# A change to a kernel

A Trainium2 kernel in raw Bass. Each change is traced through the code before it is run; then its result is given, and at the end why.

## The inputs

From the reference program:

~~~python
kernel_name = 'mk_xattn_seq_d4_seqx_r4_3a11d9'
~~~

The reference program's inputs, by name, type and shape:

~~~text
x: float32 [8, 112, 512]
ctx_1024: float32 [8, 375, 256]
pos_1xS: int32 [1, 112]
mask_BxS_ik0: int32 [8, 112]
mask_BxS2_bk0: bool [8, 375]
L0_xattn_ln_in_w: float32 [512]
L0_xattn_ln_post_attn_w: float32 [512]
L0_xattn_ln_post_cross_w: float32 [512]
L0_xattn_v_qkv: float32 [512, 1536]
L0_xattn_l_qkv: float32 [512, 1536]
L0_xattn_v_dense: float32 [512, 512]
L0_xattn_l_dense: float32 [512, 512]
L0_xattn_cq_w: float32 [512, 256]
L0_xattn_ckv_w: float32 [256, 512]
L0_xattn_cdense_w: float32 [256, 512]
L0_xattn_v_gate: float32 [512, 1376]
L0_xattn_v_up: float32 [512, 1376]
L0_xattn_v_down: float32 [1376, 512]
L0_xattn_l_gate: float32 [512, 1376]
L0_xattn_l_up: float32 [512, 1376]
L0_xattn_l_down: float32 [1376, 512]
L1_xattn_ln_q_g: float32 [512]
L1_xattn_ln_q_b: float32 [512]
L1_xattn_Wq: float32 [512, 1024]
L1_xattn_Wkv: float32 [256, 2048]
L1_xattn_Wo: float32 [1024, 512]
L1_xattn_attn_gate: float32 [1]
L1_xattn_ln_ff_g: float32 [512]
L1_xattn_ln_ff_b: float32 [512]
L1_xattn_W1: float32 [512, 2048]
L1_xattn_W2: float32 [2048, 512]
L1_xattn_ff_gate: float32 [1]
L2_xattn_W_mem: float32 [512, 256]
L2_xattn_W_gate: float32 [512, 1024]
L2_xattn_b_gate: float32 [512]
L2_xattn_norm_w: float32 [512]
L3_xattn_ln_q_g: float32 [512]
L3_xattn_ln_q_b: float32 [512]
L3_xattn_Wq: float32 [512, 1024]
L3_xattn_Wkv: float32 [256, 2048]
L3_xattn_Wo: float32 [1024, 512]
L3_xattn_attn_gate: float32 [1]
L3_xattn_ln_ff_g: float32 [512]
L3_xattn_ln_ff_b: float32 [512]
L3_xattn_W1: float32 [512, 2048]
L3_xattn_W2: float32 [2048, 512]
L3_xattn_ff_gate: float32 [1]
~~~

## The kernel

This version passes the check below. Parts that the changes do not touch are left out, as marked.

~~~python
from contextlib import ExitStack
import concourse.bass as bass
from concourse import mybir
F32 = mybir.dt.float32
F32R = mybir.dt.float32r
U8 = mybir.dt.uint8
I32 = mybir.dt.int32
ALU = mybir.AluOpType
ACT = mybir.ActivationFunctionType
AX_X = mybir.AxisListType.X
P = 128
SCRATCH = 1024
B, S, D = 8, 112, 512
T = B * S
HALF = T // 2
BPH = B // 2
KD = D // P
S2, CC, KEYS = 375, 256, 125
KC = CC // P
CH = S2 // KEYS
NH = 16
ITILES = 11
INNER = 1024
FF = 2048
BLOCKS = 8
SLOT = BLOCKS * P
RAW_RING = 3
RING = 4
BIG = 3.4028234663852886e38
LAG = 2
NPROB = 6
NMASK = 4
NTURN = 5
POOL = 3
STORED = [("qk", 8), ("v", 4), ("dense", 4), ("kv0", 1), ("cq", 1), ("cdense", 1), ("gu", 22), ("down", 11),
          ("kv1", 4), ("Wq1", 4), ("Wo1", 4), ("kv3", 4), ("ff1", 16), ("mem", 1), ("memT", 1), ("gate", 4),
          ("Wq3", 4), ("Wo3", 4), ("ff3", 16)]
STORED0 = {}
N_STORED = 0
for _name, _n in STORED:
    STORED0[_name] = N_STORED
    N_STORED += _n
PLAIN = {"mem", "memT", "gate"}
ETILES = 2 * ITILES
def mlp_chunks():
    out = []
    for i in range(ETILES):
        out.append(("gu", i))
        if i % 2:
            out.append(("down", i // 2))
    return out
def uses(name):
    n = dict(STORED)[name]
    if name == "gu":
        return [(half, m, c) for half in range(2) for m, c in mlp_chunks()]
    if name in ("ff1", "ff3", "gate"):
        return [(half, name, c) for half in range(2) for c in range(n)]
    return [(0, name, c) for c in range(n)]
def batches(kind, *bs):
    return [(0, kind, b) for b in bs]
def per_batch(L):
    out = []
    for b in range(2, B):
        out += [(0, f"q{L}", 2 * b - 2), (0, f"ctx{L}", b), (0, f"q{L}", 2 * b - 1)]
    return out + batches(f"q{L}", 2 * B - 2, 2 * B - 1)
def with_kv1(chunks):
    out = list(chunks)
    for c, u in enumerate(uses("kv1")):
        out.insert(out.index((1, "gu", 4 + 4 * c)), u)
    return out
WORK = (uses("qk") + uses("v") + batches("ctx0", 0, 1) + uses("dense") + uses("kv0") + uses("cq") + batches("mcross", 0, 1) +
        [u for b in range(2, B) for u in ((0, "ctx0", b), (0, "mcross", b))] + uses("cdense") + with_kv1(uses("gu")) +
        batches("ctx1", 0, 1) + uses("Wq1") + batches("q1", 0, 1) + uses("Wo1") + per_batch(1) + uses("kv3") +
        uses("ff1") + uses("mem") + uses("memT") + uses("gate") +
        batches("ctx3", 0, 1) + uses("Wq3") + batches("q3", 0, 1) + uses("Wo3") + per_batch(3) + uses("ff3"))
MASKINGS = ("mcross",)
USES = [u for u in WORK if u[1] not in ("q1", "q3") + MASKINGS]
USES_OF = {name: uses(name) for name in ("kv0", "kv1", "kv3")}
USE_NO = {u: n for n, u in enumerate(USES)}
SPLITS = [u for u in WORK if u[1] not in PLAIN and u[1] not in MASKINGS]
SPLIT_NO = {u: n for n, u in enumerate(SPLITS)}
RING_USES = [u for u in SPLITS if u[1][:2] not in ("kv", "ct", "q1", "q3")]
RING_NO = {u: n for n, u in enumerate(RING_USES)}
VECS = ["L0_xattn_ln_in_w", "L0_xattn_ln_post_cross_w", "L0_xattn_ln_post_attn_w",
        "L1_xattn_ln_q_g", "L1_xattn_ln_q_b", "L1_xattn_ln_ff_g", "L1_xattn_ln_ff_b",
        "L2_xattn_norm_w", "L2_xattn_b_gate",
        "L3_xattn_ln_q_g", "L3_xattn_ln_q_b", "L3_xattn_ln_ff_g", "L3_xattn_ln_ff_b"]
C_ID, C_MEAN, C_ROT, C_COS, C_SIN, C_CAUSAL, C_POS, C_EVEN, C_ODD, C_H4, C_H8, C_END = (
    0, 128, 256, 384, 512, 640, 752, 753, 754, 755, 759, 767)
NORMS = [("rms", "L0_xattn_ln_in_w", None, 1e-6), ("rms", "L0_xattn_ln_post_cross_w", None, 1e-6),
         ("rms", "L0_xattn_ln_post_attn_w", None, 1e-6),
         ("ln", "L1_xattn_ln_q_g", "L1_xattn_ln_q_b", 1e-5), ("ln", "L1_xattn_ln_ff_g", "L1_xattn_ln_ff_b", 1e-5),
         ("rms", "L2_xattn_norm_w", None, 1e-6),
         ("ln", "L3_xattn_ln_q_g", "L3_xattn_ln_q_b", 1e-5), ("ln", "L3_xattn_ln_ff_g", "L3_xattn_ln_ff_b", 1e-5)]
S_PART = {"s": range(KD), "s0": range(2), "s1": range(2, KD)}
LATE = (1, 2)
X_PART = {"x": range(KD), "x0": range(1), "x1": range(1, 2), "x2": range(2, 3), "x3": range(3, KD)}
class PoolPlan:
    def __init__(self):
        self.n = 0
        self.count = {"act": 0, "dve": 0}
        self.tiles = {}
        self.order = []
        self.bank = []
        self.banks = list(range(POOL))
        self.last = {}
    def use(self, banks):
        self.banks = list(banks)
    def add(self, key, who):
        self.count[who] += 1
        self.bank.append(self.banks[0])
        self.banks = self.banks[1:] + self.banks[:1]
        self.tiles[key] = (self.n, who, self.count[who])
        self.order.append((who, self.count[who]))
        self.n += 1
        return self.n - 1
class Attention:
    def __init__(self, name, nh, nk, group, outgroup, mask, k_heads, v_heads, sem):
        self.name, self.nh, self.nk, self.group, self.outgroup, self.mask = name, nh, nk, group, outgroup, mask
        self.chunks = 1 if nk <= P else CH
        self.kw = nk // self.chunks
        self.steps = B * nh
        self.k_heads, self.v_heads = k_heads, v_heads
        self.k_slots = 3 if mask == "keys" else 2
# ... lines 125 to 140 left out
def build(nc, xT, ctxF, ctxK, kmask, tt, ttT, pos, walls, vecs, gates, consts, outT):
    ctx = ExitStack()
    with ctx:
        place = [SCRATCH + 128]
        def at(name, shape, dt, offset):
            return nc.alloc_sbuf_tensor_at(name, shape, dt, offset=offset)
        def sb(name, shape, dt=F32):
            size = 1 if dt == U8 else 4
            for d in shape[1:]:
                size *= d
            offset = place[0]
            place[0] += -(-size // 32) * 32
            return at(name, shape, dt, offset)
        def sem(name):
            return ctx.enter_context(nc.semaphore(name))
# ... lines 156 to 210 left out
        kk2 = sb("kk2", [P, 2, 376], F32R)
        cst = sb("cst", [P, C_END])
        vec = sb("vec", [P, len(VECS), KD])
        cosT = sb("cosT", [P, S])
# ... lines 215 to 240 left out
        psum = ctx.enter_context(nc.psum_tensor("psum", [P, 8, 512], F32))
        def pool_bank(n):
            return psum[:, plan.bank[n], :]
        def s_bank(a, s):
            return psum[0:S, (3, 4, 1, 2)[s % a.s_banks], :]
        def t_bank(g):
            return psum[:, 5 + g % 2, :]
        pv_bank = psum[:, 7, :]
        ident = cst[:, C_ID:C_ID + P]
        mean_w = cst[:, C_MEAN:C_MEAN + P]
        rot_w = cst[:, C_ROT:C_ROT + P]
        causal = cst[0:S, C_CAUSAL:C_CAUSAL + S]
        raw_in = [sem(f"raw_in{i}") for i in range(RAW_RING)]
        split_h = sem("split_h")
# ... lines 255 to 282 left out
        chain = sem("chain")
# ... lines 284 to 293 left out
        centred = sem("centred")
        att_self = Attention("self", NH, S, 4, 4, "causal", 0, 0, sem)
        att_c0 = Attention("cross0", NH, S2, 1, 8, None, 8, 16, sem)
        att_1 = Attention("cross1", NH, S2, 1, 4, "keys", 2, 4, sem)
        att_2 = Attention("memory", 1, S2, 1, 1, None, 0, 0, sem)
        att_3 = Attention("cross3", NH, S2, 1, 4, "keys", 2, 4, sem)
        ATT = {"0": att_c0, "1": att_1, "3": att_3}
# ... lines 301 to 308 left out
        def norm_done(eng, nn, half, k=KD - 1):
            eng.wait_ge(normed, turn_of[nn, half] * KD + k + 1)
        def tile_done(eng, key):
            _, who, count = plan.tiles[key]
            eng.wait_ge(emptied[who], count)
        def hcols(half):
            return slice(half * HALF, (half + 1) * HALF)
        def bcols(b):
            return slice(b * S, (b + 1) * S)
        def by_half(ms, mpc, hooks):
            seq = []
            for half in range(2):
                for m in range(ms):
                    seq.append(("tile", half, m, m // mpc))
                    seq += hooks.get((half, m), [])
            return seq
        def qk_order(hooks):
            seq = []
            for group in range(2):
                for half in range(2):
                    for m in range(4 * group, 4 * group + 4):
                        seq.append(("tile", half, m, m))
                        seq += hooks.get((group, half, m), [])
            return seq
        def spread(nn, half, first):
            at_ = dict(s0=3, s1=4, v=5, r=6, f0=7, f1=8, f2=9, f3=10, f4=11)
            if NORMS[nn][0] == "ln":
                at_.update(a=1, m=2)
            at_ = dict(sorted(at_.items(), key=lambda e: e[1]))
            return parts(nn, half, **{p: (first, m) for p, m in at_.items()})
        def parts(nn, half, **at_):
            out = {}
            for p, key in at_.items():
                out.setdefault(key, []).append(("norm", nn, half, p))
            return out
        def both(*hooks):
            out = {}
            for h in hooks:
                for key, v in h.items():
                    out[key] = out.get(key, []) + v
            return out
        SEQ = {
            "qk": [("norm", 0, 0, "s"), ("norm", 0, 0, "v"), ("table",), ("norm", 0, 0, "f")] + qk_order(parts(0, 1, s=(0, 0, 0), v=(0, 0, 1), f=(0, 0, 1))),
            "dense": by_half(4, 1, parts(1, 0, x=(0, 3), v=(1, 1), f=(1, 2))),
            "cq": [("norm", 1, 1, "x")] + by_half(2, 2, parts(1, 1, v=(0, 1), f=(0, 1))),
# ... lines 354 to 373 left out
        MLPS = ["mlp", "ff1", "ff3"]
        HIDDEN = {"mlp": ETILES, "ff1": 16, "ff3": 16}
        hid0 = {"mlp": 0, "ff1": 2 * ETILES, "ff3": 2 * ETILES + 32}
        def hid_no(name, half, m):
            return hid0[name] + half * HIDDEN[name] + m
        def mlp_out(name, half):
            return (MLPS.index(name) * 2 + half) * KD
        X_OF_NORM = {1: "dense", 2: "cdense", 3: "mlp", 4: "Wo1", 7: "Wo3"}
        def x_ready(eng, nn, half, k):
# ... lines 383 to 394 left out
        def x_whole(eng, nn, half):
            if nn == 0:
                x_ready(eng, nn, half, 0)
            else:
                x_ready(eng, nn, half, KD - 1)
        def norm_src(nn):
            return fused if nn == 5 else x
        RAW = [("qk",) + it[1:3] for it in SEQ["qk"] if it[0] == "tile"]
        def projected(a, s):
            if not a.k_heads:
                return []
            first = {att_c0: -4}.get(a, 1)
            second = {att_c0: -1}.get(a, 2)
            if s == -1:
                return [("K", i, 0) for i in range(a.k_slots - 1)] + ([("V", 0, 0), ("V", 0, 1)] if second < 0 else [])
            out = []
            if s % a.k_heads == 0:
                out.append(("K", s // a.k_heads + a.k_slots - 1, 0))
            for part, shift in enumerate((first, second)):
                if (s - shift) % a.v_heads == 0:
                    out.append(("V", (s - shift) // a.v_heads, part))
            return [u for u in out if u[1] < a.steps // (a.k_heads if u[0] == "K" else a.v_heads)]
        def keys_of(a, i):
            return kk[:, i % a.k_slots] if i % a.k_slots < 2 else kk2
        def head_of(a, s):
            h = s % a.nh
            return h // 8 * 8 + (0, 2, 4, 6, 1, 3, 5, 7)[h % 8] if a is att_c0 else h
        block = ctx.enter_context(nc.Block())
        @block.tensor
        def _(pe):
            def begin_tile(key, who):
                n = plan.add(key, who)
                bank_free(plan.bank[n])
                plan.last[plan.bank[n]] = n
                return n
            def bank_free(bank):
                if bank in plan.last:
                    w, count = plan.order[plan.last[bank]]
                    pe.wait_ge(emptied[w], count)
            def product(out, pairs):
                for i, (lhsT, rhs) in enumerate(pairs):
                    last = nc.tensor.matmul(out, lhsT, rhs, start=(i == 0), stop=(i == len(pairs) - 1))
                return last
            def product3(out, quads):
                n = len(quads)
                for i, (ah, al, bh, bl) in enumerate(quads):
                    nc.tensor.matmul(out, ah, bh, start=(i == 0), stop=False)
                    nc.tensor.matmul(out, ah, bl, start=False, stop=False)
                    last = nc.tensor.matmul(out, al, bh, start=False, stop=(i == n - 1))
                return last
            def product3_early(out, quads, nn, half):
                n = len(quads)
                for i, (ah, al, bh, bl) in enumerate(quads):
                    pe.wait_ge(nhigh, split_turn[nn, half] * KD + i + 1)
                    nc.tensor.matmul(out, ah, bh, start=(i == 0), stop=False)
                    nc.tensor.matmul(out, al, bh, start=False, stop=False)
                for i, (ah, al, bh, bl) in enumerate(quads):
                    norm_done(pe, nn, half, i)
                    last = nc.tensor.matmul(out, ah, bl, start=False, stop=(i == n - 1))
                return last
            def chunk(name, c, use=0):
                u = (use, name, c)
                if name in PLAIN:
                    n = USE_NO[u]
                    pe.wait_ge(raw_in[n % RAW_RING], 16 * (n // RAW_RING + 1))
                    return raw[:, n % RAW_RING, :]
                n = RING_NO[u]
                pe.wait_ge(split_l, SPLIT_NO[u] + 1)
                return wh[:, n % RING, :], wl[:, n % RING, :]
            def norm_part(nn, half, part):
                kind = NORMS[nn][0]
                if part == "m":
                    n = begin_tile(("mean", nn, half), "dve")
                    pe.wait_ge(summed_up, sum_no[nn, half, "m"])
                    nc.tensor.matmul(pool_bank(n)[:, 0:HALF], mean_w, total[:, :], start=True, stop=True)\
                        .then_inc(tile_ready, 1)
                elif part == "v":
                    n = begin_tile(("var", nn, half), "act")
                    pe.wait_ge(summed_up, sum_no[nn, half, "v"])
                    nc.tensor.matmul(pool_bank(n)[:, 0:HALF], mean_w, total[:, :], start=True, stop=True)\
                        .then_inc(tile_ready, 1)
            qk_seen = [0]
            def tables():
                pe.wait_ge(onehot_done, 1)
                for i, c in enumerate((C_COS, C_SIN)):
                    n = begin_tile(("table", i), "act")
                    nc.tensor.matmul(pool_bank(n)[:, 0:S], cst[0:S, c:c + P], onehot[:, :],
                                     start=True, stop=True).then_inc(tile_ready, 1)
            def stage(name, rhs_of, nblocks, who, mpc, ready=None, nn=None, items=None, only=None):
                seq = SEQ[name]
                first_of = {}
                for j, it in enumerate(seq):
                    if it[0] == "tile":
                        first_of.setdefault(it[1], j)
                key = (lambda it: (it[1], it[3])) if name == "gate" else (lambda it: (0, it[3]))
                last_use = {key(it): j for j, it in enumerate(seq) if it[0] == "tile"}
                for j in items or range(len(seq)):
                    it = seq[j]
                    if it[0] == "norm":
                        norm_part(*it[1:])
                        continue
                    if it[0] == "table":
                        tables()
                        continue
                    _, half, m, c = it
                    use, _c = key(it)
                    w = chunk(name, c, use)
                    first = first_of[half] == j
                    if ready and (first or name in PLAIN):
                        ready(half, m)
                    for e in range(len(who)) if only is None else [only]:
                        n = begin_tile((name, half, m, e) if len(who) > 1 else (name, half, m), who[e])
                        out = pool_bank(n)[:, 0:HALF]
                        base = ((m % mpc) * len(who) + e) * nblocks
                        blk = [slice((base + i) * P, (base + i + 1) * P) for i in range(nblocks)]
                        if name in PLAIN:
                            last = product(out, [(w[:, blk[i]], rhs_of(half, i)) for i in range(nblocks)])
                        else:
                            quads = [(w[0][:, blk[i]], w[1][:, blk[i]], *rhs_of(half, i)) for i in range(nblocks)]
                            if nn is not None and first and e == 0:
                                last = product3_early(out, quads, nn, half)
                            else:
                                last = product3(out, quads)
                        last.then_inc(tile_ready, 1)
                    if name == "qk":
                        if qk_seen[0] >= 1:
                            rotate(qk_seen[0] - 1)
                        qk_seen[0] += 1
                    if last_use[key(it)] == j and only in (None, len(who) - 1):
                        chunk_last[(use, name, c)] = (tile_ready, plan.n)
            def mlp(name, nn):
                nt = HIDDEN[name]
                def down(half, i):
                    g = hid_no(name, half, i)
                    if name == "mlp":
                        u = (half, "down", i // 2)
                        base = (i % 2) * KD
                        done_with = i % 2 == 1
                    else:
                        u = (half, name, i)
                        base = KD
                        done_with = True
                    w = chunk(u[1], u[2], u[0])
                    if i == 0 and mlp_out(name, half):
# ... lines 539 to 541 left out
                    for m in range(KD):
                        blk = slice((base + m) * P, (base + m + 1) * P)
                        out = psum[:, 4 + m, 0:HALF]
                        nc.tensor.matmul(out, w[0][:, blk], ah, start=(i == 0), stop=False)
                        nc.tensor.matmul(out, w[0][:, blk], al, start=False, stop=False)
                        last = nc.tensor.matmul(out, w[1][:, blk], ah, start=False, stop=(i == nt - 1))
                    last.then_inc(acc_step, 1)
                    if done_with:
                        chunk_last[u] = (acc_step, g + 1)
                items = SEQ[name]
                for j, it in enumerate(items):
# ... lines 553 to 555 left out
                    _, half, m, _c = it
                    w = chunk("gu" if name == "mlp" else name, m, half)
                    src = [(nh_[:, k, hcols(half)], nl_[:, k, hcols(half)]) for k in range(KD)]
                    for e in range(2 if name == "mlp" else 1):
# ... lines 560 to 567 left out
                    if name == "mlp":
                        chunk_last[(half, "gu", m)] = (tile_ready, plan.n)
                    if m >= 1:
                        down(half, m - 1)
                    if m == nt - 1:
                        down(half, m)
            def project(a, kind, i, part):
# ... lines 575 to 577 left out
                L = a.name[-1]
# ... lines 579 to 597 left out
            def scores(a, s):
                b, h = s // a.nh, s % a.nh
                if h == 0:
                    if a is att_self:
                        pe.wait_ge(rope_done, 16)
                    elif a is att_2:
                        pe.wait_ge(ctx2_in[b % 2], 16 * (b // 2 + 1))
                        tile_done(pe, ("mem", 1, 1))
                    elif a is att_c0:
                        pe.wait_ge(laid_out, b + 1)
                if a.mask == "keys" and s % 8 == 0:
                    pe.wait_ge(split_l, SPLIT_NO[0, "q" + a.name[-1], s // 8] + 1)
                if a.k_heads and s % a.k_heads == 0:
                    tile_done(pe, (a.name, "K", s // a.k_heads, 0))
                if a is att_2:
                    if s >= 2:
                        pe.wait_ge(a.exped, s - 1)
                    product(s_bank(a, s)[:, 0:a.nk], [(hw[:, k, bcols(b)], ctxb[:, b % 2, k, 0:S2]) for k in range(KC)])\
                        .then_inc(a.scored, 1)
                    return
                if s >= a.s_banks:
                    if a is att_c0:
                        pe.wait_ge(a.exped, s - a.s_banks + 2)
                    else:
                        pe.wait_ge(a.maxed, s)
                elif a is att_c0:
                    for bank in (3, 4) if s == 0 else (1, 2, 5, 6, 7):
                        bank_free(bank)
                wide = a.nk + a.nk % 2
                passes = [(0, 0), (0, 1), (1, 0)] if a.k_heads else [(0, 0)]
                for n, (i, j) in enumerate(passes):
                    for t in (s, s + 1):
                        h = head_of(a, t)
                        if a is att_self:
                            rows = slice(32 * (h % 4), 32 * (h % 4) + 32)
                            q, k = qT[rows, h // 4, bcols(b)], kT[rows, h // 4, bcols(b)]
                        elif a is att_c0:
                            rows = slice(32 * (h % 8 // 2), 32 * (h % 8 // 2) + 32)
                            q, k = qmx[rows, b % 2, i, h // 8, h % 2, :], keys_of(a, s // 8)[rows, j, :]
                        else:
                            rows = slice(64 * (h % 2), 64 * (h % 2) + 64)
                            q, k = (qd, ql)[i][rows, s // 8 % 2, h // 2 % 4, :], keys_of(a, s // 2)[rows, j, :]
                        last = nc.tensor.matmul(s_bank(a, t)[:, 0:wide], q, k, start=(n == 0), stop=(n == len(passes) - 1))
                        if n == len(passes) - 1:
                            last.then_inc(a.scored, 1)
            def turn(a, s):
                g = s // a.group
                pe.wait_ge(a.exped if a is att_c0 else a.scaled, s + 1)
                if g >= 2 and s % a.group == 0:
                    pe.wait_ge(a.probs_out, g - 1)
                for c in range(a.chunks):
                    o = (s % a.group + c) * S
                    last = nc.tensor.transpose(t_bank(g)[0:a.kw, o:o + S],
                                               probs[s % NPROB][:, c * a.kw:(c + 1) * a.kw], ident[0:S, 0:S])
                last.then_inc(a.turned, 1)
            def weigh(a, u):
                s0 = u * a.quad
                b, h0 = s0 // a.nh, s0 % a.nh
                p = s0 // a.outgroup
                pe.wait_ge(a.probs_out, (u + 1) * a.quad // a.group)
                if a is att_self and h0 == 0:
                    tile_done(pe, ("vproj", b, 1))
                if a.v_heads and s0 % a.v_heads == 0:
                    tile_done(pe, (a.name, "V", s0 // a.v_heads, 1))
                if s0 % a.outgroup == 0 and p >= 1:
                    pe.wait_ge(a.out, p)
                if a is att_c0:
                    pe.wait_ge(a.recip, u + 1)
                    nc.tensor.transpose(pv_bank[:, (2 + u % 2) * S:(3 + u % 2) * S],
                                        rexp[:, u % 2].rearrange("p h n -> p (h n)"), ident[0:S, 0:S])
                if a is att_2:
                    pe.wait_ge(ctxt_in[b % 4], 16 * (b // 4 + 1))
                    pT = probsT[s0 % NTURN]
                    for e in range(KC):
                        last = product(pv_bank[:, e * S:(e + 1) * S],
                                       [(ctxt[0:KEYS, b % 4, c * CC + e * P:c * CC + (e + 1) * P], pT[0:KEYS, c * S:(c + 1) * S])
                                        for c in range(CH)])
                    last.then_inc(a.summed, 1)
                    return
                if a is att_self:
                    pT = probsT[u % NTURN]
                    for j in range(4):
                        h = h0 + j
                        last = nc.tensor.matmul(pv_bank[32 * j:32 * j + 32, 0:S], vS[:, b, 32 * h:32 * h + 32],
                                                pT[0:S, j * S:(j + 1) * S], start=True, stop=True)
                    last.then_inc(a.summed, 1)
                    return
                for pair in ((0, 1, 2, 3),) if a is att_c0 else ((0, 1), (2, 3)):
                    for c in range(CH):
                        for i in pair:
                            h = head_of(a, s0 + i)
                            pT = probsT[(s0 + i) % NTURN][0:KEYS, c * S:(c + 1) * S]
                            if a is att_c0:
                                o, w, ov, col = 32 * (h // 2 % 4), 32, 32 * (h // 2), h % 2
                            else:
                                o, w, ov, col = 64 * (h % 2), 64, 64 * (h % 4), h // 2 % 2
                            slot = s0 // a.v_heads % 2
                            last = nc.tensor.matmul(pv_bank[o:o + w, col * S:(col + 1) * S],
                                                    v1[0:KEYS, slot, c, ov:ov + w], pT,
                                                    start=(c == 0), stop=(c == CH - 1))
                last.then_inc(a.summed, 1)
            def values(b, e, k):
                if k == 0:
                    begin_tile(("vproj", b, e), ("act", "dve")[e])
                n = plan.n - 1
                h_, l_ = chunk("v", 2 * e + k // 2)
                cols = slice((k % 2) * D, (k % 2) * D + D)
                out = pool_bank(n)[0:S, :]
                high, low = nh_[:, k, bcols(b)], nl_[:, k, bcols(b)]
                nc.tensor.matmul(out, high, h_[:, cols], start=(k == 0), stop=False)
                nc.tensor.matmul(out, high, l_[:, cols], start=False, stop=False)
                last = nc.tensor.matmul(out, low, h_[:, cols], start=False, stop=(k == KD - 1))
                if k == KD - 1:
                    last.then_inc(tile_ready, 1)
                    if b == B - 1:
                        for c in (2 * e, 2 * e + 1):
                            chunk_last[(0, "v", c)] = (tile_ready, plan.n)
            def attention(a):
                pairs, wide = a.steps // a.pair, a.quad // a.pair
                for n in range(pairs + LAG + 2):
                    heads = range(a.pair * n, a.pair * n + a.pair)
                    if n < pairs:
                        scores(a, heads[0])
                        for s in heads:
                            for unit in projected(a, s):
                                project(a, *unit)
                            if a is att_self and s % 2 == 0 and s // NH + 1 < B:
                                values(s // NH + 1, s % NH // 8, s % 8 // 2)
                        if a is att_self and n >= pairs - 8:
                            i = n - (pairs - 8)
                            dense(items=[i // 2], only=i % 2)
                    if 0 <= n - LAG < pairs:
                        for s in heads:
                            turn(a, s - LAG * a.pair)
                    w = n - LAG - 1
                    if 0 <= w < pairs and w % wide == wide - 1:
                        weigh(a, w // wide)
            pe.wait_ge(cst_in, 16)
            def nhl(half, i):
                return nh_[:, i, hcols(half)], nl_[:, i, hcols(half)]
            def rotate(i):
                pe.wait_ge(raw_qk, i + 1)
                n = begin_tile(("rot", i), "dve")
                nc.tensor.matmul(pool_bank(n)[:, 0:HALF], rot_w, scr[:, i % 2, :],
                                 start=True, stop=True).then_inc(tile_ready, 1)
            def dense(items, only=None):
                stage("dense", nhl, KD, ("dve", "dve"), 1, items=items, only=only,
                      ready=lambda half, m: pe.wait_ge(att_self.out, att_self.steps // 8 * (half + 1)))
            stage("qk", nhl, KD, ("dve", "dve"), 1, nn=0)
            rotate(len(RAW) - 1)
            for e in range(2):
                for k in range(KD):
                    values(0, e, k)
            attention(att_self)
            pe.wait_ge(att_self.out, att_self.steps // 4)
            plan.use(range(8))
            dense(items=range(4, len(SEQ["dense"])))
            for unit in projected(att_c0, -1):
                project(att_c0, *unit)
            stage("cq", nhl, KD, ("dve",), 2, nn=1)
            plan.use([0])
            attention(att_c0)
            pe.wait_ge(att_c0.exped, att_c0.steps)
            plan.use(range(POOL + 1))
            stage("cdense", nhl, KC, ("dve",), 4, ready=lambda half, m: pe.wait_ge(att_c0.out, att_c0.steps // 16 * (half + 1)))
            mlp("mlp", 2)
            plan.use(range(POOL))
            bank_free(POOL)
            for L, a, nq, nf in ((1, att_1, 3, 4), (3, att_3, 6, 7)):
                for unit in projected(a, -1):
                    project(a, *unit)
                stage(f"Wq{L}", nhl, KD, ("act",), 2, nn=nq)
                attention(a)
                stage(f"Wo{L}", lambda half, i: (oh8[:, i, hcols(half)], ol8[:, i, hcols(half)]), 8, ("dve",), 1,
                      ready=lambda half, m, a=a: pe.wait_ge(a.out, a.steps // a.outgroup // 2 * (half + 1)))
                mlp(f"ff{L}", nf)
                if L == 1:
                    stage("mem", lambda half, i: x[:, i, hcols(half)], KD, ("act",), 2,
                          ready=lambda half, m: pe.wait_ge(acc_used, mlp_out("ff1", half) + KD))
                    attention(att_2)
                    stage("memT", lambda half, i: pc[:, i, hcols(half)], KC, ("act",), 4,
                          ready=lambda half, m: pe.wait_ge(att_2.out, B))
# ... lines 780 to 782 left out
        def _(act):
            given = [0]
            def empty(key):
                n, who, count = plan.tiles[key]
                given[0] += 1
                assert who == "act" and count == given[0]
                act.wait_ge(tile_ready, n + 1)
                return pool_bank(n)
            def norm_part(nn, half, part):
                kind, wname, bname, e = NORMS[nn]
                if part in X_PART:
                    x_whole(act, nn, half)
                    act.wait_ge(vec_in, 16)
                    for k in X_PART[part]:
                        i = turn_of[nn, half] * KD + k
                        nc.scalar.activation(nh_[:, k, hcols(half)], x[:, k, hcols(half)], ACT.Copy,
                                             scale=vec[:, VECS.index(wname), k:k + 1]).then_inc(nhigh, 1)
                        if i >= 2:
                            act.wait_ge(sq_used, i - 1)
# ... lines 802 to 821 left out
                elif part[0] == "f" and nn != 5 and nn not in LATE:
                    for k in range(KD) if part == "f" else [int(part[1])]:
# ... lines 824 to 826 left out
                        if kind == "ln":
                            ins = nc.scalar.activation(nh_[:, k, hcols(half)], xc[:, k, :], ACT.Identity,
                                                       bias=vec[:, VECS.index(bname), k:k + 1])
                        else:
                            ins = nc.scalar.copy(nh_[:, k, hcols(half)], xc[:, k, :])
                        ins.then_inc(nhigh, 1)
            def stage(name, each):
                for it in SEQ[name]:
                    if it[0] == "norm":
                        norm_part(*it[1:])
                    elif it[0] == "table":
                        for i, dst in enumerate((cosT, sinT)):
                            bank = empty(("table", i))
                            nc.scalar.copy(dst[:, :], bank[:, 0:S]).then_inc(emptied["act"], 1)
                    elif each:
                        each(it[1], it[2])
            def context(a, b):
                if a is att_2:
                    act.dma_start(ctxb[:, b % 2, :, 0:S2], ctxF[b]).then_inc(ctx2_in[b % 2], 16)
                elif a.mask == "keys":
                    if b >= 2:
                        act.wait_ge(a.masked, b - 1)
                    act.dma_start(mask8[:, b % 2, :], kmask[b].partition_broadcast(S)).then_inc(a.mask_in[b % 2], 16)
# ... lines 850 to 878 left out
            def attention(a):
                pairs = a.steps // a.pair
                for n in range(pairs + LAG):
                    heads = range(a.pair * n, a.pair * n + a.pair)
                    if n < pairs and a is not att_c0:
                        exponents(a, heads)
                    for s in heads if n < pairs else ():
                        for unit in projected(a, s):
                            project(a, *unit)
                        if a is att_self and s % 8 == 7 and s // NH + 1 < B:
                            values(s // NH + 1, s % NH // 8)
                        if a.mask == "keys" and s % NH == NH - 1 and s // NH + 2 < B:
                            context(a, s // NH + 2)
                        if a is att_2 and s + 2 < B:
                            context(a, s + 2)
                    for t in range(heads[0] - LAG * a.pair, heads[0] - LAG * a.pair + a.pair):
                        if t < 0 or t % a.group < a.group - 1:
                            continue
# ... lines 897 to 902 left out
                        if a is att_2 and 3 <= g < B - 1:
                            act.wait_ge(a.summed, g - 2)
                            key_major(g + 1)
                    if n < pairs and a is att_c0:
                        exponents(a, heads)
            def key_major(b):
                act.dma_start(ctxt[0:KEYS, b % 4, :], ctxK[b]).then_inc(ctxt_in[b % 4], 16)
# ... lines 910 to 913 left out
            act.wait_ge(eps_done, 2)
            stage("qk", None)
            act.wait_ge(gate_in_s, 16)
            nc.scalar.activation(gate_t[:, :], gate_in[:, :], ACT.Tanh).then_inc(gate_done, 1)
            act.wait_ge(vmT_done, 2)
            act.wait_ge(rope_done, 16)
            def values(b, e):
                if e:
                    return
                bank = empty(("vproj", b, 0))
                if b >= 2:
                    tile_done(act, ("vproj", b - 2, 1))
                nc.scalar.activation(vtmp[:, b % 2, :], bank[0:S, :], ACT.Copy,
                                     scale=vmT[:, 0, b:b + 1]).then_inc(emptied["act"], 1)
            values(0, 0)
            attention(att_self)
            act.wait_ge(att_self.summed, att_self.steps // att_self.quad)
            stage("dense", None)
            for unit in projected(att_c0, -1):
                project(att_c0, *unit)
            def cq(half, m):
                tile_done(act, ("cq", half, m))
                nc.scalar.copy(qch[:, m, hcols(half)], xc[:, half * KC + m, :]).then_inc(q_high, 1)
# ... lines 937 to 943 left out
                def high(g, src):
                    if name == "mlp":
                        act.wait_ge(hid_done, g + 1)
                    if g >= 2:
                        act.wait_ge(acc_step, g - 1)
                    nc.scalar.copy(hid_h[:, g % 2, :], src).then_inc(hid_high, 1)
# ... lines 950 to 967 left out
            for L, a in ((1, att_1), (3, att_3)):
                for unit in projected(a, -1):
                    project(a, *unit)
                def wq(half, m, L=L):
                    bank = empty((f"Wq{L}", half, m))
                    nc.scalar.mul(q1[:, m, hcols(half)], bank[:, 0:HALF], -0.125).then_inc(emptied["act"], 1)
                stage(f"Wq{L}", wq)
                attention(a)
                if L == 1:
                    for b in range(2):
                        context(att_2, b)
                    act.wait_ge(att_1.summed, att_1.steps // att_1.quad)
                    for b in range(4):
                        key_major(b)
                stage(f"Wo{L}", None)
                stage(f"ff{L}", hidden(f"ff{L}"))
                if L == 1:
                    def memp(half, m):
                        bank = empty(("mem", half, m))
                        nc.scalar.mul(hw[:, m, hcols(half)], bank[:, 0:HALF], -float(D) ** -0.5).then_inc(emptied["act"], 1)
# ... lines 988 to 992 left out
                    def memt(half, m):
                        bank = empty(("memT", half, m))
                        nc.scalar.copy(mc[:, m, hcols(half)], bank[:, 0:HALF]).then_inc(emptied["act"], 1)
                    stage("memT", memt)
                    def fgate(half, m):
                        i = half * KD + m
                        bank = empty(("gate", half, m))
                        if i >= 2:
                            act.wait_ge(fused_done, i - 1)
                        nc.scalar.activation(scr[:, i % 2, :], bank[:, 0:HALF], ACT.Sigmoid,
                                             bias=vec[:, VECS.index("L2_xattn_b_gate"), m:m + 1])\
                            .then_inc(emptied["act"], 1)
                    stage("gate", fgate)
        @block.vector
        def _(dve):
            given = [0]
            links = [0]
            def link(ins):
                links[0] += 1
                ins.then_inc(chain, 1)
                return links[0]
            def empty(key):
                n, who, count = plan.tiles[key]
                given[0] += 1
                assert who == "dve" and count == given[0]
                dve.wait_ge(tile_ready, n + 1)
                return pool_bank(n)
            def sum_free(nn, half, what):
                j = sum_no[nn, half, what] - 2
                if j >= 0:
                    dve.wait_ge(tile_ready, plan.tiles[sums[j]][0] + 1)
# ... lines 1024 to 1117 left out
            def stage(name, each, items=None):
                for j in items or range(len(SEQ[name])):
                    it = SEQ[name][j]
                    if it[0] == "norm":
                        norm_part(*it[1:])
                    elif each and it[0] == "tile":
                        each(it[1], it[2])
            def residual(name, gate=None):
                def each(half, m):
                    bank = empty((name, half, m))
                    xs = x[:, m, hcols(half)]
                    if gate is None:
                        ins = nc.vector.tensor_add(xs, bank[:, 0:HALF], xs)
                    else:
                        ins = nc.vector.scalar_tensor_tensor(xs, bank[:, 0:HALF], gate_t[:, gate:gate + 1], xs,
                                                             ALU.mult, ALU.add)
                    ins.then_inc(emptied["dve"], 1)
                return each
            def out_group(a, p):
                dve.wait_ge(a.summed, (p + 1) * a.outgroup // a.quad)
                s = p * a.outgroup
                b, h = s // a.nh, s % a.nh
# ... lines 1140 to 1162 left out
            def project(a, kind, i, part):
                if kind == "V":
                    return
                bank = empty((a.name, kind, i, part))
                dve.wait_ge(a.k_high, i + 1)
                own = keys_of(a, i)
                last = nc.vector.tensor_sub(own[:, 1, :], bank[:, 0:376], own[:, 0, :].bitcast(F32))
                last.then_inc(emptied["dve"], 1)
            def values(b, e):
                if not e:
                    return
                bank = empty(("vproj", b, 1))
                tile_done(dve, ("vproj", b, 0))
                nc.vector.scalar_tensor_tensor(vS[:, b, :], bank[0:S, :], vmT[:, 1, b:b + 1], vtmp[:, b % 2, :],
                                               ALU.mult, ALU.add).then_inc(emptied["dve"], 1)
# ... lines 1178 to 1197 left out
            def quad_sums(a, u):
                dve.wait_ge(a.exped, 4 * u + 4)
                if u >= 2:
                    dve.wait_ge(a.summed, u - 1)
                own, j = slice(4 * (u % 2), 4 * (u % 2) + 4), u % 2
                nc.vector.reciprocal(rexp[:, j, :, 16 * j:16 * j + 16],
                                     rsum8[:, own].unsqueeze(2).broadcast_to([S, 4, 16])).then_inc(a.recip, 1)
# ... lines 1205 to 1274 left out
            def part_of(name, half, m, e, scale, out):
                bank = empty((name, half, m, e))
                mine = (vm, vml)[e][:, half * BPH:(half + 1) * BPH, :].rearrange("p b s -> p (b s)")
                n = link(nc.vector.scalar_tensor_tensor(out, bank[:, 0:HALF], scale, mine, ALU.mult, ALU.mult))
                dve.wait_ge(chain, n)
                dve.sem_inc(emptied["dve"], 1)
# ... lines 1281 to 1299 left out
            done = [0]
            def qk(half, m):
                i = done[0]
                done[0] += 1
                out = scr[:, i % 2, :]
                t = scr[:, 2 + m % 2, :]
                for e, dst in enumerate((out, t)):
                    part_of("qk", half, m, e, -float(32) ** -0.5 if m < KD else 1.0, dst)
                nc.vector.tensor_add(out, out, t).then_inc(raw_qk, 1)
                dve.wait_ge(raw_qk, i + 1)
                if i >= 1:
                    rope(i - 1)
            def dense(half, m, parts=(0, 1)):
                xs = x[:, m, hcols(half)]
                for e in parts:
                    t = scr[:, 2 * (m % 2) + e, :]
                    part_of("dense", half, m, e, 1.0, t)
                    ins = nc.vector.tensor_add(xs, xs, t)
                    if e == 0:
                        dve.wait_ge(chain, link(ins))
                    else:
                        ins.then_inc(dense_done, 1)
# ... lines 1322 to 1328 left out
            def cq(half, m):
                bank = empty(("cq", half, m))
                nc.vector.scalar_tensor_tensor(xc[:, half * KC + m, :], bank[:, 0:HALF], -0.25, rstd[:, :],
                                               ALU.mult, ALU.mult).then_inc(emptied["dve"], 1)
                if m < KC - 1:
                    return
                for j in range(KC):
                    i = half * KC + j
                    dve.wait_ge(q_high, i + 1)
                    nc.vector.tensor_sub(qcl[:, j, hcols(half)], xc[:, i, :], qch[:, j, hcols(half)].bitcast(F32))\
                        .then_inc(q_low, 1)
# ... lines 1340 to 1344 left out
                def low(g, src):
                    dve.wait_ge(hid_high, g + 1)
                    nc.vector.tensor_sub(hid_l[:, g % 2, :], src, hid_h[:, g % 2, :].bitcast(F32)).then_inc(hid_low, 1)
# ... lines 1348 to 1393 left out
                    def fuse(half, m):
                        i = half * KD + m
                        cols = hcols(half)
                        tile_done(dve, ("gate", half, m))
                        t = scr[:, 2 + i % 2, :]
                        dve.wait_ge(chain, link(nc.vector.tensor_mul(t, scr[:, i % 2, :], mc[:, m, cols])))
                        nc.vector.tensor_add(fused[:, m, cols], t, x[:, m, cols]).then_inc(fused_done, 1)
                    stage("gate", fuse)
        @block.gpsimd
        def _(pool):
            def projected_all(a, b):
                return 1 + max(plan.tiles[a.name, "K", (b + 1) * NH // a.k_heads - 1, 0][0],
                               plan.tiles[a.name, "V", (b + 1) * NH // a.v_heads - 1, 1][0])
            def slot(u):
# ... lines 1408 to 1421 left out
                if name == "kv0":
                    pool.wait_ge(att_self.scored, att_self.steps)
                    return chunk_raw, kv0h[:, :], kv0l[:, :]
                if name[:2] == "kv":
                    if name == "kv1":
                        pool.wait_ge(att_c0.scored, att_c0.steps)
                    else:
                        pool.wait_ge(tile_ready, projected_all(att_1, B - 1))
# ... lines 1430 to 1450 left out
            def lay_out(u):
                _, name, b = u
                pool.wait_ge(q_low, (b // BPH + 1) * KC)
                if b >= 2:
                    pool.wait_ge(att_c0.scored, NH * (b - 1))
                work = [(qmx[:, b % 2, i, :, j, :], t[:, :, bcols(b)].bitcast(F32), (C_EVEN, C_ODD)[j])
                        for j in range(2) for i, t in enumerate((qch, qcl))]
                for dst, src, col in work:
                    last = nc.gpsimd.tensor_scalar(dst, src, cst[:, col:col + 1], None, ALU.mult)
                last.then_inc(laid_out, 1)
# ... lines 1461 to 1482 left out
        def _(sp):
            sp.dma_start(scr[0:S, 3, 0:S].bitcast(I32), pos.partition_broadcast(S)).then_inc(pos_in, 16)
            sp.dma_start(cst[:, :], consts).then_inc(cst_in, 16)
            sp.dma_start(vself[:, 0:T].bitcast(I32), tt.partition_broadcast(P)).then_inc(tt_in, 16)
            sp.dma_start(scr[0:S, 2, 2 * B:4 * B].bitcast(I32), ttT).then_inc(ttT_in, 16)
# ... lines 1488 to 1503 left out
def kernel(**inputs):
# ... lines 1505 to 1507 left out
    def get(name):
        return np.asarray(inputs[name])
    def blocks(w, m):
        k_tiles = -(-w.shape[0] // P)
        out = np.zeros((k_tiles, P, P), w.dtype)
        part = w[:, m * P:(m + 1) * P]
        for k in range(k_tiles):
            rows = part[k * P:(k + 1) * P]
            out[k, :rows.shape[0], :rows.shape[1]] = rows
        return list(out)
    def v(name):
        return get(name)
    walls = np.zeros((N_STORED, P, SLOT), np.float32)
    def put(name, c, blist):
        for i, blk in enumerate(blist):
            walls[STORED0[name] + c][:, i * P:(i + 1) * P] = blk
    def put_tiles(name, ms, mpc, weights):
        for m in range(ms):
            if m % mpc == 0:
                acc = []
            for w in weights:
                acc += blocks(w, m)
            if m % mpc == mpc - 1 or m == ms - 1:
                put(name, m // mpc, acc)
    def out_blocks(w, k):
        out = np.zeros((P, D), w.dtype)
        rows = w[k * P:(k + 1) * P]
        out[:rows.shape[0]] = rows
        return [out[:, m * P:(m + 1) * P] for m in range(KD)]
    vq, lq = v("L0_xattn_v_qkv"), v("L0_xattn_l_qkv")
    put_tiles("qk", 8, 1, [vq, lq])
# ... lines 1539 to 1561 left out
    def rows_first(w):
        k = w.shape[0] // P
        return np.ascontiguousarray(w.reshape(k, P, w.shape[1]).transpose(1, 0, 2).reshape(P, -1))
# ... lines 1565 to 1578 left out
    emb = np.tile(freqs, (1, P // 16))
# ... lines 1580 to 1592 left out
    after = np.concatenate([types[1:], np.zeros_like(types[:1])])
# ... lines 1594 to 1608 left out
    args = [nc.dram_tensor(f"in_{n}", a.shape, mybir.dt.from_np(a.dtype), kind="ExternalInput").ap()
            for n, a in arrays.items()]
    out = nc.dram_tensor("outT", [P, KD, T], F32, kind="ExternalOutput").ap()
# ... lines 1612 to 1616 left out
~~~

## The check

Each version is built for the chip and then run in the instruction-level simulator with its race detector on. The run must end, and the outputs must be finite and agree with the reference within bounds. A version can fail by a data race, a semaphore race, a deadlock, NaN or inf, wrong values, a read of memory that it has not written, or a refusal by the build. The simulator fills memory that was never written with NaN and refuses most reads of bytes that still belong to an earlier tile.

## Change 1, to the kernel above

~~~diff
--- before.py
+++ after.py
@@ -63,10 +63,11 @@
     for b in range(2, B):
         out += [(0, f"q{L}", 2 * b - 2), (0, f"ctx{L}", b), (0, f"q{L}", 2 * b - 1)]
     return out + batches(f"q{L}", 2 * B - 2, 2 * B - 1)
+KV1_AT = [(0, "gu", 7), (0, "gu", 16), (1, "gu", 3), (1, "gu", 12)]
 def with_kv1(chunks):
     out = list(chunks)
     for c, u in enumerate(uses("kv1")):
-        out.insert(out.index((1, "gu", 4 + 4 * c)), u)
+        out.insert(out.index(KV1_AT[c]), u)
     return out
 WORK = (uses("qk") + uses("v") + batches("ctx0", 0, 1) + uses("dense") + uses("kv0") + uses("cq") + batches("mcross", 0, 1) +
         [u for b in range(2, B) for u in ((0, "ctx0", b), (0, "mcross", b))] + uses("cdense") + with_kv1(uses("gu")) +
@@ -473,6 +474,9 @@
                     pe.wait_ge(summed_up, sum_no[nn, half, "v"])
                     nc.tensor.matmul(pool_bank(n)[:, 0:HALF], mean_w, total[:, :], start=True, stop=True)\
                         .then_inc(tile_ready, 1)
+            def keep_warm(n, bank=7):
+                for _ in range(n):
+                    nc.tensor.matmul(psum[:, bank, 0:HALF], mean_w, cst[:, 0:HALF], start=True, stop=True)
             qk_seen = [0]
             def tables():
                 pe.wait_ge(onehot_done, 1)
@@ -500,6 +504,8 @@
                     use, _c = key(it)
                     w = chunk(name, c, use)
                     first = first_of[half] == j
+                    if name == "qk" and first:
+                        keep_warm(6)
                     if ready and (first or name in PLAIN):
                         ready(half, m)
                     for e in range(len(who)) if only is None else [only]:
@@ -716,6 +722,8 @@
                 pairs, wide = a.steps // a.pair, a.quad // a.pair
                 for n in range(pairs + LAG + 2):
                     heads = range(a.pair * n, a.pair * n + a.pair)
+                    if a is att_c0 and n == 2:
+                        keep_warm(3)
                     if n < pairs:
                         scores(a, heads[0])
                         for s in heads:
@@ -729,6 +737,8 @@
                     if 0 <= n - LAG < pairs:
                         for s in heads:
                             turn(a, s - LAG * a.pair)
+                    if a is att_self and n > pairs:
+                        keep_warm(1, 3)
                     w = n - LAG - 1
                     if 0 <= w < pairs and w % wide == wide - 1:
                         weigh(a, w // wide)
@@ -743,6 +753,7 @@
             def dense(items, only=None):
                 stage("dense", nhl, KD, ("dve", "dve"), 1, items=items, only=only,
                       ready=lambda half, m: pe.wait_ge(att_self.out, att_self.steps // 8 * (half + 1)))
+            keep_warm(10)
             stage("qk", nhl, KD, ("dve", "dve"), 1, nn=0)
             rotate(len(RAW) - 1)
             for e in range(2):
~~~

### Trace

1. The diff, in order.
 - `KV1_AT` and `with_kv1`: the four `kv1` chunks move in `WORK` from before half 1's `gu` 4, 8, 12, 16 to before `(0,gu,7)`, `(0,gu,16)`, `(1,gu,3)`, `(1,gu,12)`. `USES`, `SPLITS`, `USE_NO` and `SPLIT_NO` renumber; the raw ring is touched.
 - `keep_warm(n, bank=7)`: PE matmuls into `psum[:, bank, 0:HALF]` from `mean_w` and `cst[:, 0:HALF]`, with no increment.
 - `stage`: six into bank 7 at the first `qk` tile of each half.
 - `attention`: three into bank 7 at `att_c0`, n == 2.
 - `attention`: one into bank 3 per trip of `att_self` with n > pairs.
 - Before `stage("qk")`: ten into bank 7.

2. Operands. HALF = 8·112/2 = 448. The output is 448 fp32 = 1792 bytes, within one 2048-byte bank. The stationary operand is 128 columns, `cst[:, 128:256]`; the moving one is `cst[:, 0:448]` of 767 columns. Both are F32, in SBUF, on 128 partitions. The writer is SP's `sp.dma_start(cst[:, :], consts).then_inc(cst_in, 16)`, and PE runs `pe.wait_ge(cst_in, 16)` before any `keep_warm`. The whole tile is loaded, so nothing unwritten is read. The products are never consumed. Columns 0:448 hold the identity, mean, rotation and part of the cosine table, so the causal block at 640 is not involved. Legal and initialised.

3. Ten at the start and six per half in `qk`. Does any engine touch bank 7 then? `PoolPlan` starts with `range(POOL)` = banks 0, 1, 2; the norm, table, qk and rot tiles all come from `begin_tile`, hence those banks. Score banks start at 3, turn banks are 5 and 6, and `pv_bank` is first written in `weigh` of `att_self`. Half 0 fires at its m = 0 and half 1 at its first tile in group 0, so twice in all. No accumulation group is open in bank 7. The next user is PE's own `weigh`, whose matmuls have `start=True`; the Trainium skill's PSUM page states that matmuls start and complete in program order, so the junk lands first. DVE's first read waits on `a.summed`, which is incremented by the later matmul. Closed.

4. Does an extra start=True clear bits of a running sum? The zero region is one bank times its quadrants. The `qk` tiles are complete groups in banks 0-2. Bank 7 is separate, so none is cleared.

5. `att_self` tail, bank 3. `scores` issues s and s+1 together, so the pair is 2: steps = 8·16 = 128, pairs = 64. `s_banks` is assigned in left-out lines; since pool banks 1 and 2 are live during `att_self`, the plausible value is 2, placing step 126 in bank 3 and 127 in bank 4. Is bank 3 still being read when PE overwrites it?
 - n = 64: the condition is false.
 - n = 65: `0 <= n - LAG < pairs` holds (63), so `turn` runs for 130-4 = 126 and 127, each behind `pe.wait_ge(a.scaled, s + 1)`, that is 127 and then 128. `keep_warm(1, 3)` comes after these in program order. A scaled probability of step 127 follows the exponent and the maximum of all steps, if the left-out `exponents` keeps the obvious chain. So the last readers of bank 3 are done.
 - n = 66, 67: no scores and no turn; PE writes bank 3 again, then perhaps `weigh` into bank 7.
 With four banks the last holder of bank 3 would be step 124, earlier still. The read side closes at `a.scaled`.

6. What follows in bank 3? The interleaved `dense` tiles at n = 56..63 use pool banks 0-2. After attention, `plan.use(range(8))` lets a dense tile take bank 3; it opens with `start=True` on the same engine, and DVE reads it only after `tile_ready`. `values` accumulates across trips in a pool bank, and its last batch (b = 7) ends before n = 64. Closed.

7. `att_c0`, n == 2, bank 7. Before it, dense, K/V and cq tiles used all eight banks, so bank 7 may hold a tile that DVE or ACT still reads. Trips:
 - n = 0, s = 0: `bank_free(3)` and `bank_free(4)`.
 - n = 1, s = 2: `for bank in (3, 4) if s == 0 else (1, 2, 5, 6, 7): bank_free(bank)` waits for the last tile of bank 7; earlier tiles of that bank were waited for at each `begin_tile`. This needs `s_banks` = 4, which the branch itself implies, as otherwise its second list would never be used.
 - n = 2: `keep_warm(3)` runs before `scores(4)`, after that wait. In between, projections use only bank 0 through `plan.use([0])`.
 The first `weigh` has w = n-3 with w % 2 == 1, so w = 1 at n = 4. No DVE read of `pv_bank` is pending: self-attention's were closed by `pe.wait_ge(att_self.out, att_self.steps // 4)`. The K tile's high-half reader is covered too, since DVE's `dve.wait_ge(a.k_high, i + 1)` precedes its emptied increment. Closed.

8. `kv1` indices. `uses("gu")` has `(half, "gu", i)` for i in 0..21, so all four anchors exist. Chunks 0..3 keep ascending order, and insertions before an anchor do not remove a later one. Numbering is derived from `WORK` everywhere printed; `kv1` is excluded from `RING_USES`, so `wh`/`wl` slots do not shift.

9. Can the earlier place deadlock? PE's wait for `(0,gu,7)` is `split_l >= SPLIT_NO+1`, which now includes `kv1` chunk 0. Pool's printed wait for it is `att_c0.scored >= att_c0.steps`, met before PE reaches `cdense`. Nothing later on PE is needed. The raw slot is DMA'd in `USES` order, also derived. `project` for `att_1` comes after the whole mlp, past every `kv1` split. No cycle in the printed lines.

10. Is the destination of `kv1` still in use during mlp half 0? Its address and any alias are left out. Before gu 7 in half 0 the ring order is gu 4, gu 5, down 2, gu 6. With RING = 4, gu 6 takes the slot of down 1, whose last use is `down(half, 3)`, issued after gu 4. So Pool cannot be at chunk 0 until PE is well into half 0, past `cdense`. Attention leftovers are therefore dead. What would newly overlap is only something dead by a chunk's old place but alive after its new one, such as temporaries of norm 2, half 1. The printed guard names only `att_c0.scored`, which suggests buffers from cross attention 0; `kv3` waits on `projected_all(att_1, B - 1)`, the readers of `kv1` itself. No printed line shows a conflict.

11. Weighing. No fault follows from the printed lines. The riskiest new PSUM access is the bank 7 write at `att_c0` n == 2, closed by `bank_free(7)` in `scores` at s = 2; the bank 3 write is closed by the `a.scaled` waits in `turn`. The remaining doubt is the unseen placement of the `kv1` destination. The forecast is a pass.

Verdict before the run: it passes the check (chance of passing: 86 in 100).

### Result

The version passed the check. It also gave the right result on a Trainium2 chip.

## Why change 1 passed

A near version failed with a data race:

~~~text
PsumBankConflict: PSUM bank conflict (core 0): DVE READ(psum) and the earlier PE WRITE(psum) both use PSUM bank 7, partitions 0-31, and nothing orders them: the earlier instruction is PE instruction #1096 and engine DVE is only synchronized with PE instructions through #1092.
Prior Instruction I-1712 :  PE Matmult wait:S[self_out]>=30 out=[dt.float32@psum_set+3584:[[4096, 128], [1, 448]]] in=[dt.float32@cst_95_set:[[767, 128], [1, 448]], dt.float32@cst_95_set+128:[[767, 128], [1, 128]]] start_tensor_calc=True stop_tensor_calc=True tile_size=(128, 128) tile_position=(0, 0) 
[cut]
~~~

From that version to this one:

~~~diff
--- before.py
+++ after.py
@@ -475,7 +475,7 @@
                     nc.tensor.matmul(pool_bank(n)[:, 0:HALF], mean_w, total[:, :], start=True, stop=True)\
                         .then_inc(tile_ready, 1)
-            def keep_warm(n):
+            def keep_warm(n, bank=7):
                 for _ in range(n):
-                    nc.tensor.matmul(psum[:, 7, 0:HALF], mean_w, cst[:, 0:HALF], start=True, stop=True)
+                    nc.tensor.matmul(psum[:, bank, 0:HALF], mean_w, cst[:, 0:HALF], start=True, stop=True)
             qk_seen = [0]
             def tables():
@@ -725,7 +725,4 @@
                     if a is att_c0 and n == 2:
                         keep_warm(3)
-                    if a is att_self and n > pairs:
-                        pe.wait_ge(a.out, a.steps // a.outgroup - (pairs + LAG + 2 - n))
-                        keep_warm(1)
                     if n < pairs:
                         scores(a, heads[0])
@@ -741,4 +738,6 @@
                         for s in heads:
                             turn(a, s - LAG * a.pair)
+                    if a is att_self and n > pairs:
+                        keep_warm(1, 3)
                     w = n - LAG - 1
                     if 0 <= w < pairs and w % wide == wide - 1:
~~~

The easiest place to break is the warm-up in the last trips of `attention(att_self)`. A junk matmul there overwrites a PSUM bank that another engine may still read, and its own instruction adds no order against that reader.

The near version wrote bank 7, the bank of `weigh`, under `pe.wait_ge(a.out, a.steps // a.outgroup - (pairs + LAG + 2 - n))`. With 128 steps, outgroup 4 and 64 pairs, this asks for 29, 30 and 31 at n = 65, 66 and 67. Unit 30 is weighed at n = 64 and unit 31 at n = 66, so finished reads need 31, 31 and 32. The message shows the n = 66 matmul, `S[self_out]>=30`, as PE #1096, with DVE ordered only through #1092. Two turns and two warm-ups after #1092 make exactly that count, so #1092 is the last matmul of unit 30, whose DVE read is open.

This version writes bank 3 and places the call after `turn`. At n = 65 those turns pass `pe.wait_ge(a.exped if a is att_c0 else a.scaled, s + 1)` for 127 and 128, by which every score has been consumed. Bank 3 then has no reader until the dense tiles, which PE writes later in program order. The rule, order accesses per PSUM bank, comes from the message and the Trainium skill's PSUM page.

The trace in hindsight. The forecast was right. Step 5 decided it: it ran n = 65 with the waits on 127 and 128 and saw no scores at n = 66 and 67. Step 6 closed the next users of bank 3, and step 7 closed bank 7 before cross attention with `bank_free`. Step 5 rested on left-out lines for `s_banks` and for the chain from score to `scaled`. Steps 9 and 10 rested on left-out Pool guards and on the unseen placement of the `kv1` destination. The pass under the race detector and the right result on the chip settle these doubts for the program that was run.

To carry over. When a dummy matmul is added to keep TensorE busy, list the last reader of its bank on the other engines and compute the count that this read produces at each trip, drain trips included. A bank whose readers an existing wait has already covered is the safer target.
